# A change to a kernel

A Trainium2 kernel in Tile for eight cores. Each change is traced through the code before it is run; then its result is given, and at the end why.

## The inputs

From the reference program:

~~~python
kernel_name = 'mk_cond_seq_d1_seqx_r4_5a38b0'
_drawn_inputs = setup_float32
def setup_float32(seed: int=0):
    np.random.seed(seed)
    _w = jnp.asarray
    def _rec_inputs():
        import jax
        import jax.numpy as jnp
        _rk = jax.random.key(0)
        x = -0.0003929 + 0.9999 * jax.random.normal(jax.random.fold_in(_rk, 1), (16, 256, 256), jnp.float32)
        _lenS = 256 - jax.random.randint(jax.random.fold_in(_rk, 7), (16,), 0, max(1, 256 // 4) + 1, jnp.int32)
        _lenS2 = 256 - jax.random.randint(jax.random.fold_in(_rk, 8), (16,), 0, max(1, 256 // 4) + 1, jnp.int32)
        cond_256 = -0.0209273 + 1.04763 * jax.random.normal(jax.random.fold_in(_rk, 11), (16, 64), jnp.float32)
        return (x, cond_256)
    x, cond_256 = _rec_inputs()
    def _L0_cond_setup():
        import jax, jax.numpy as jnp
        import numpy as np
        EPS = 1e-06
        def act_quant(x):
            scale = 127.0 / jnp.clip(jnp.max(jnp.abs(x), axis=-1, keepdims=True), 1e-05, None)
            return jnp.clip(jnp.round(x * scale), -128.0, 127.0) / scale
        def weight_quant(w):
            scale = 1.0 / jnp.clip(jnp.mean(jnp.abs(w)), 1e-05, None)
            return jnp.clip(jnp.round(w * scale), -1.0, 1.0) / scale
        key = jax.random.key(0)
        k0, k1, k2, k3, k4 = jax.random.split(key, 5)
        B, S, D, FF, C = (4, 1024, 256, 1024, 64)
        return {'x': jax.random.normal(k0, (B, S, D), jnp.float32), 'cond': jax.random.normal(k1, (B, C), jnp.float32), 'norm_w': jax.random.normal(k2, (D, C), jnp.float32) * 0.02, 'up_w': jax.random.normal(k3, (2 * FF, D), jnp.float32) * 0.02, 'down_w': jax.random.normal(k4, (D, FF), jnp.float32) * 0.02}
    _L0_cond_all = _L0_cond_setup()
    _L0_cond_in = {k: v for k, v in _L0_cond_all.items() if k in ('norm_w', 'up_w', 'down_w')}
    del _L0_cond_all
    return {'x': x, 'cond_256': cond_256, 'L0_cond_norm_w': _L0_cond_in['norm_w'], 'L0_cond_up_w': _L0_cond_in['up_w'], 'L0_cond_down_w': _L0_cond_in['down_w']}
def setup_float32(seed=0):
    import zlib
    import numpy as np
    out = dict(_drawn_inputs(seed))
    spreads = {}
    factors = {'cond_256': 8.0, 'L0_cond_norm_w': 8.0}
    for name, (base, spread) in spreads.items():
        noise = np.random.default_rng([zlib.crc32(name.encode()), seed]).standard_normal(out[name].shape)
        drawn = base * np.exp(spread * noise) if base else spread * noise
        out[name] = jnp.asarray(drawn.astype(out[name].dtype))
    for name, factor in factors.items():
        out[name] = (out[name] * factor).astype(out[name].dtype)
    return out
def setup_inputs():
    return {k: jnp.asarray(v).astype(jnp.bfloat16) for k, v in setup_float32(0).items()}
~~~

## The kernel

This version passes the check below.

~~~python
import contextlib
import concourse.bass as bass
import concourse.tile as tile
from concourse import mybir
from concourse.libnrt import PhysicalAddress, logical_to_physical_core_id
from concourse.masks import make_identity
from concourse.replica_groups import get_dma_mask_from_physical
BF16 = mybir.dt.bfloat16
FP16 = mybir.dt.float16
FP32 = mybir.dt.float32
ACT = mybir.ActivationFunctionType
ALU = mybir.AluOpType
AX = mybir.AxisListType
CORES = 8
NT = 4
OFF = 1536.0
def input_shard_spec():
    eight = ("core_a", "core_b", "hbm")
    return {"x": (eight, None, None), "cond_256": (eight, None)}
def kernel(tc, ins, outs):
    nc = tc.nc
    E = mybir.EngineType
    x, cond = ins["x"], ins["cond_256"]
    norm_w, up_w, down_w = ins["L0_cond_norm_w"], ins["L0_cond_up_w"], ins["L0_cond_down_w"]
    out_v = outs[0][:, :, :].rearrange("(r b) (p k) d -> b k p r d", r=CORES, p=128)
    with (
        tc.sbuf_pool(name="const", bufs=1) as cp,
        tc.sbuf_pool(name="work", bufs=1) as wp,
        tc.psum_pool(name="pt", bufs=2) as pt,
        tc.psum_pool(name="pu", bufs=4) as pu,
        tc.psum_pool(name="py", bufs=2) as py,
        contextlib.ExitStack() as stack,
    ):
        def const(name, shape, dt=FP32):
            return cp.tile([128] + shape, dt, name=name)
        groups = [((1, 4), (4, 8))] * (NT - 1) + [((1, 4), (4, 6), (6, 8))]
        slot = {(j, g): i for i, (j, g) in enumerate((j, g) for j in range(NT) for g in groups[j])}
        recv = {
            (j, (lo, hi)): const(f"recv{j}{lo}", [hi - lo, 256], BF16) for j, (lo, hi) in slot
        }
        shared = {key: r[:] for key, r in recv.items()}
        own = [const(f"own{b}", [2, 256], BF16) for b in range(2)]
        out_sb = [own[j // 2][:, j % 2, :] for j in range(NT)]
        x_sb = const("x_sb", [2, 2, 256], BF16)
        nw_sb = const("nw_sb", [2, 64], BF16)
        cd_sb = const("cd_sb", [2, 64], BF16)
        upT = {f0: const(f"upT{f0}", [2, 512], BF16) for f0 in (0, 4, 8, 12)}
        dnT = const("dnT", [8, 256], BF16)
        zero = const("zero", [512], BF16)
        id_b = const("id_b", [128], BF16)
        ones = const("ones", [128])
        nhalf = const("nhalf", [1])
        noff = const("noff", [1])
        warm = const("warm", [1])
        prod = const("prod", [64])
        sc = {(dt, b): const(f"sc{dt}{b}", [1]) for dt in range(2) for b in range(2)}
        hT = {(dt, b): const(f"hT{dt}{b}", [2, 128], BF16) for dt in range(2) for b in range(2)}
        ssq = [const(f"ssq{j}", [1]) for j in range(NT)]
        junk = const("junk", [256], BF16)
        ms = [const(f"ms{j}", [1]) for j in range(NT)]
        rstd = [const(f"rstd{j}", [2]) for j in range(2)]
        fl2 = [const(f"fl{b}", [2]) for b in range(2)]
        fl = [fl2[j // 2][:, j % 2 : j % 2 + 1] for j in range(NT)]
        cap = [const(f"cap{j}", [1]) for j in range(NT)]
        vs = {(3, 0): const("vs30", [512])}
        asum = const("asum", [1])
        absw = [const(f"absw{h}", [4, 256], BF16) for h in range(2)]
        ones_b = const("ones_b", [1], BF16)
        mean = const("mean", [1])
        wsc = const("wsc", [1])
        ta = [const(f"ta{h}", [4, 256], FP16) for h in range(2)]
        wqT = [const(f"wqT{h}", [4, 256], FP16) for h in range(2)]
        id_h = const("id_h", [128], FP16)
        cut = (2, 3)
        hq = [const(f"hq{j}", [1025 + (j in cut)], BF16) for j in range(NT)]
        sq = [const(f"sq{j}", [1]) for j in range(NT)]
        qo = [const(f"qo{j}", [1024], FP16) for j in range(NT)]
        bm = [const(f"bm{j}", [1]) for j in range(NT)]
        rr = const("rr", [1])
        dx = const("dx", [128], BF16)
        rb = [const(f"rb{j}", [1]) for j in range(NT)]
        u2 = [const(f"u{b}", [2]) for b in range(2)]
        u = [u2[j // 2][:, j % 2 : j % 2 + 1] for j in range(NT)]
        inv = [const(f"inv{j}", [1]) for j in range(NT)]
        qT = [[const(f"qT{j}{h}", [4, 128], FP16) for h in range(2)] for j in range(NT)]
        psx, pvg, gg, psy = {}, {}, {}, {}
        def load_up(f0):
            nc.sync.dma_start_transpose(upT[f0][:], up_w[f0 * 128 : f0 * 128 + 512, :])
        def load_dn():
            nc.sync.dma_start_transpose(dnT[:], down_w[:, :])
        def warm_mm(n):
            pw = py.tile([128, 512], FP32, name="pw", tag="y")
            for _ in range(n):
                nc.tensor.matmul(pw[:], zero[:, 0:128], zero[:], start=True, stop=True)
        def square(j):
            nc.scalar.activation(
                junk[:], x_sb[:, j // 2, j % 2, :], ACT.Square, accum_out=ssq[j][:]
            )
        in_t = ((2, 0, "g"), (2, 0, "v"), (0, 1, "v"), (1, 1, "v"))
        def up_half(j, ch, which):
            pool, tag = (pt, "t") if (j, ch, which) in in_t else (pu, "u")
            ps = pool.tile([128, 512], FP32, name="p" + which, tag=tag)
            pvg[j, ch, which] = ps
            f0 = 4 * ch + (8 if which == "g" else 0)
            for dt in range(2):
                nc.tensor.matmul(
                    ps[:], hT[dt, j // 2][:, j % 2, :], upT[f0][:, dt, :],
                    start=dt == 0, stop=dt == 1,
                )
        def up_first(which):
            f0 = 8 if which == "g" else 0
            for i in range(2):
                pool, tag = (pu, "u") if which == "g" else (py, "y")
                ps = pool.tile([128, 256], FP32, name="p" + which, tag=tag)
                pvg[0, i, which, 0] = ps
                for dt in range(2):
                    nc.tensor.matmul(
                        ps[:], hT[dt, 0][:, 0, :], upT[f0][:, dt, i * 256 : i * 256 + 256],
                        start=dt == 0, stop=dt == 1,
                    )
        def gelu_first(i):
            g = wp.tile([128, 256], FP32, name="g", tag=f"g00{i}")
            gg[0, i, 0] = g
            nc.scalar.activation(g[:], pvg[0, i, "g", 0][:], ACT.Gelu, scale=rstd[0][:, 0:1])
        def mult_first(i):
            nc.vector.tensor_tensor(
                hq[0][:, i * 256 : i * 256 + 256], pvg[0, i, "v", 0][:], gg[0, i, 0][:], ALU.mult
            )
        def up_mm(j, ch):
            up_half(j, ch, "g")
            up_half(j, ch, "v")
        def gelu(j, ch):
            g = wp.tile([128, 512], vs[j, ch].dtype if (j, ch) in vs else FP32, name="g", tag=f"g{j}{ch}")
            gg[j, ch] = g
            nc.scalar.activation(g[:], pvg[j, ch, "g"][:], ACT.Gelu, scale=rstd[j // 2][:, j % 2 : j % 2 + 1])
        def mult(j, ch):
            v = vs[j, ch] if (j, ch) in vs else pvg[j, ch, "v"]
            nc.vector.tensor_tensor(
                hq[j][:, ch * 512 : (ch + 1) * 512], v[:], gg[j, ch][:], ALU.mult
            )
        def copy_v(j, ch):
            nc.scalar.activation(vs[j, ch][:], pvg[j, ch, "v"][:], ACT.Copy)
        def mult_p(j, ch):
            nc.gpsimd.tensor_tensor(
                hq[j][:, ch * 512 : (ch + 1) * 512], vs[j, ch][:], gg[j, ch][:], ALU.mult
            )
        def absmax(j, ch, part=0):
            width = 256 if j in cut else 512
            with nc.allow_low_precision(reason="a maximum of bf16 values is a bf16 value"):
                nc.vector.tensor_reduce(
                    bm[j][:] if ch else hq[j][:, 1024 + part : 1025 + part],
                    hq[j][:, 512:] if ch else hq[j][:, part * 256 : part * 256 + width],
                    AX.X, ALU.max, apply_absolute_value=True,
                )
        def s_rcp(j):
            nc.vector.reciprocal(rb[j][:], bm[j][:])
        def s_s(j, eng=nc.vector):
            eng.tensor_scalar(sq[j][:], rb[j][:], 127.0, cap[j][:], ALU.mult, ALU.min)
        def s_inv(j):
            nc.vector.scalar_tensor_tensor(
                inv[j][:], bm[j][:], fl[j][:], u[j][:], ALU.max, ALU.mult
            )
        def quant(j, h, eng):
            cols = slice(h * 512, (h + 1) * 512)
            eng.tensor_scalar(qo[j][:, cols], hq[j][:, cols], sq[j][:], OFF, ALU.mult, ALU.add)
        def trans_q(j, h):
            pool, tag = (pt, "t") if j < 2 else (pu, "u")
            pq = pool.tile([128, 4, 128], FP32, name="pq", tag=tag)
            for k in range(4):
                f = h * 4 + k
                nc.tensor.matmul(
                    pq[:, k, :], qo[j][:, f * 128 : (f + 1) * 128], id_h[:],
                    start=True, stop=True,
                )
            return pq
        def evac_a(j, h, pq, lo=0, hi=4):
            nc.scalar.activation(qT[j][h][:, lo:hi, :], pq[:, lo:hi, :], ACT.Copy, bias=-OFF)
        def evac_v(j, h, pq, lo=0, hi=4):
            nc.vector.tensor_scalar_add(qT[j][h][:, lo:hi, :], pq[:, lo:hi, :], -OFF)
        started = set()
        def y_mm(j, lhsT, rhs, stop):
            if j not in started:
                psy[j] = py.tile([128, 256], FP32, name="ps_y", tag="y")
            nc.tensor.matmul(psy[j][:], lhsT, rhs, start=j not in started, stop=stop)
            started.add(j)
        def y_half(j, h, stop=False, ks=range(4)):
            for k in ks:
                y_mm(j, qT[j][h][:, k, :], wqT[h][:, k, :], stop and k == 3)
        def fin(j):
            nc.vector.scalar_tensor_tensor(
                out_sb[j][:], psy[j][:], inv[j][:], x_sb[:, j // 2, j % 2, :], ALU.mult, ALU.add
            )
        def mk_u(j):
            if j == 1:
                nc.vector.tensor_scalar(u[j][:], fl[j][:], wsc[:], 1e5, ALU.mult, ALU.mult)
            else:
                nc.vector.tensor_scalar(
                    u[j][:], rstd[j // 2][:, j % 2 : j % 2 + 1], mean[:], 1 / 127.0, ALU.mult, ALU.mult
                )
        def s_r():
            nc.vector.tensor_tensor(rr[:].bitcast(BF16)[:, 1:2], sq[1][:], u[1][:], ALU.mult)
        def s_rinv():
            nc.vector.reciprocal(inv[1][:], rr[:])
        def mk_dx():
            nc.gpsimd.tensor_scalar(dx[:], id_b[:], rr[:], 1.0, ALU.mult, ALU.mult)
        def y_x(j, stop=False):
            y_mm(j, dx[:], x_sb[:, j // 2, j % 2, :], stop)
        def fin_a(j):
            nc.scalar.activation(own[j // 2][:, j % 2, :], psy[j][:], ACT.Copy, scale=inv[j][:])
        def mk_rstd(j):
            nc.vector.tensor_scalar(ms[j][:], ssq[j][:], 1.0 / 256.0, 1e-6, ALU.mult, ALU.add)
            nc.gpsimd.tensor_tensor(rstd[j // 2][:, j % 2 : j % 2 + 1], ms[j][:], nhalf[:], ALU.pow)
        def mk_floor(j):
            nc.gpsimd.tensor_scalar(
                fl[j][:], ms[j][:], rstd[j // 2][:, j % 2 : j % 2 + 1], 1e-5, ALU.mult, ALU.mult
            )
        def mk_cap(j):
            nc.gpsimd.tensor_scalar(
                cap[j][:], rstd[j // 2][:, j % 2 : j % 2 + 1], 127e5, 1.0, ALU.mult, ALU.mult
            )
        def scale_col(dt, b):
            nc.vector.tensor_tensor_reduce(
                prod[:], nw_sb[:, dt, :], cd_sb[:, b, :], 1.0, 1.0, ALU.mult, ALU.add,
                sc[dt, b][:],
            )
        def scale_x(dt, b):
            nc.vector.tensor_scalar_mul(hT[dt, b][:], psx[b][:, dt], sc[dt, b][:])
        def trans_x(b):
            ps = pt.tile([128, 2, 2, 128], BF16, name="psx", tag="t")
            psx[b] = ps
            for dt in range(2):
                for k in range(2):
                    nc.tensor.transpose(
                        ps[:, dt, k, :], x_sb[:, b, k, dt * 128 : (dt + 1) * 128], id_b[:]
                    )
        def abs_dve(h):
            nc.vector.tensor_scalar(
                absw[h][:].bitcast(mybir.dt.uint32),
                dnT[:, 4 * h : 4 * h + 4, :].bitcast(mybir.dt.uint32),
                0x7FFF7FFF, None, ALU.bitwise_and,
            )
        def abs_pe():
            ps = py.tile([128, 1], FP32, name="ps_a", tag="y")
            for i in range(16):
                c = i % 2 * 128
                nc.tensor.matmul(
                    ps[:], absw[i // 8][:, i // 2 % 4, c : c + 128], ones_b[:],
                    start=i == 0, stop=i == 15,
                )
            return ps
        def mean_abs(ps):
            nc.vector.tensor_copy(out=asum[:], in_=ps[:])
            ps_m = py.tile([128, 1], FP32, name="ps_m", tag="y")
            nc.tensor.matmul(ps_m[:], ones[:], asum[:], start=True, stop=True)
            return ps_m
        def mk_mean(ps_m):
            nc.vector.tensor_scalar(mean[:], ps_m[:], 1.0 / 262144.0, 1e-5, ALU.mult, ALU.max)
        def mk_wsc():
            nc.vector.reciprocal(wsc[:], mean[:])
        def ternary_a(h, eng):
            eng.tensor_scalar(
                ta[h][:], dnT[:, h * 4 : h * 4 + 4, :], wsc[:], OFF, ALU.mult, ALU.add
            )
        def ternary_b(h):
            nc.scalar.activation(wqT[h][:], ta[h][:], ACT.Sign, bias=noff[:])
        def gather(j):
            for arm in tc.SwitchCoreId([E.Pool, E.SP], n=128):
                base = arm.logical - arm.logical % 8
                rank = arm.logical % 8
                phys = [
                    logical_to_physical_core_id(base + r, arm.node_id_4, trn_type="TRN2")
                    for r in range(8)
                ]
                masks = [get_dma_mask_from_physical(p, phys[0]) for p in phys]
                if rank == 0:
                    if j == 0:
                        cc.wait_entry_barrier(synchronizes=list(shared.values()))
                    b, k = j // 2, j % 2
                    if k == 1:
                        nc.gpsimd.dma_start(out=out_v[b, :, :, 0, :].rearrange("k p d -> p k d"), in_=own[b][:])
                    for lo, hi in groups[j]:
                        recvd = recv[j, (lo, hi)]
                        inc = sum(m.bit_count() for m in masks[lo:hi])
                        cc.wait_inc(cc.sems[slot[j, (lo, hi)]], inc, acquire=[shared[j, (lo, hi)]])
                        nc.sync.dma_start(
                            out=out_v[b, k, :, lo:hi, :], in_=recvd[:]
                        )
                else:
                    pa = PhysicalAddress.from_phys(phys[0], node_id=arm.node_id_4)
                    to = next(g for g in groups[j] if g[0] <= rank < g[1])
                    cc.remote_dma(
                        recv[j, to][:, rank - to[0], :], out_sb[j][:],
                        remote_sem=cc.sems[slot[j, to]], pid=pa.pnc, routing_id=pa.rid,
                        dma_engine_mask=masks[rank], local_sem=cc.sems[len(slot)],
                    )
                    if j == NT - 1:
                        cc.wait_inc(
                            cc.sems[len(slot)], NT * masks[rank].bit_count(),
                            acquire_for_writing=[o[:] for o in out_sb], block_collective=True,
                        )
        with tc.manual_schedule(engines={E.PE, E.Activation, E.DVE, E.SP, E.Pool}):
            nc.sync.dma_start(
                out=x_sb[:], in_=x[:, :, :].rearrange("b (p k) d -> p b k d", p=128)
            )
            nc.scalar.dma_start(out=cd_sb[:], in_=cond[:, :].partition_broadcast(128))
            nc.gpsimd.dma_start(out=nw_sb[:], in_=norm_w[:, :].rearrange("(t p) c -> p t c", p=128))
            load_up(8)
            load_up(0)
            load_dn()
            load_up(12)
            load_up(4)
            nc.vector.memzero(zero[:])
            nc.vector.memset(warm[:], 0.0)
            nc.scalar.activation(warm[:], warm[:], ACT.Gelu)
            make_identity(nc, id_b[:])
            nc.vector.memset(nhalf[:], -0.5)
            nc.vector.memset(ones_b[:], 1.0)
            nc.vector.memset(rr[:], 0.0)
            nc.vector.memset(noff[:], -OFF)
            nc.vector.memset(ones[:], 1.0)
            nc.vector.tensor_copy(out=id_h[:], in_=id_b[:])
            warm_mm(5)
            trans_x(0)
            trans_x(1)
            warm_mm(1)
            square(0)
            scale_col(0, 0)
            mk_rstd(0)
            scale_col(1, 0)
            scale_x(0, 0)
            scale_x(1, 0)
            square(1)
            mk_rstd(1)
            scale_col(0, 1)
            scale_col(1, 1)
            scale_x(0, 1)
            scale_x(1, 1)
            square(2)
            mk_rstd(2)
            square(3)
            mk_rstd(3)
            up_first("g")
            gelu_first(0)
            gelu_first(1)
            up_first("v")
            mult_first(0)
            mult_first(1)
            up_mm(1, 0)
            gelu(1, 0)
            up_mm(2, 0)
            gelu(2, 0)
            absmax(0, 0)
            mult(1, 0)
            up_mm(3, 0)
            gelu(3, 0)
            for j in range(4):
                mk_floor(j)
            for j in range(4):
                mk_cap(j)
            abs_dve(0)
            abs_dve(1)
            mult(2, 0)
            copy_v(3, 0)
            mult_p(3, 0)
            ps_a = abs_pe()
            up_half(0, 1, "g")
            gelu(0, 1)
            ps_m = mean_abs(ps_a)
            absmax(1, 0)
            mk_mean(ps_m)
            up_half(0, 1, "v")
            up_half(1, 1, "g")
            gelu(1, 1)
            up_half(2, 1, "g")
            up_half(1, 1, "v")
            up_half(2, 1, "v")
            absmax(2, 0, 0)
            mk_wsc()
            ternary_a(0, nc.gpsimd)
            mult(0, 1)
            ternary_a(1, nc.gpsimd)
            cc = stack.enter_context(
                tc.collective(
                    replica_groups=[list(range(CORES))],
                    shared_outs=list(shared.values()),
                    sems=len(slot) + 1,
                )
            )
            gelu(2, 1)
            ternary_b(0)
            ternary_b(1)
            absmax(0, 1)
            mk_u(0)
            s_rcp(0)
            absmax(2, 0, 1)
            s_s(0)
            mult(1, 1)
            quant(0, 0, nc.gpsimd)
            quant(0, 1, nc.gpsimd)
            absmax(1, 1)
            mk_u(1)
            s_rcp(1)
            s_s(1, nc.gpsimd)
            mult(2, 1)
            absmax(3, 0, 0)
            absmax(2, 1)
            s_r()
            s_rcp(2)
            absmax(3, 0, 1)
            s_inv(0)
            s_rinv()
            up_mm(3, 1)
            pq = [trans_q(0, 0), trans_q(0, 1)]
            evac_a(0, 0, pq[0])
            evac_a(0, 1, pq[1])
            y_half(0, 0)
            gelu(3, 1)
            quant(1, 0, nc.gpsimd)
            quant(1, 1, nc.gpsimd)
            s_s(2, nc.gpsimd)
            quant(2, 0, nc.gpsimd)
            mk_dx()
            quant(2, 1, nc.gpsimd)
            pq10 = trans_q(1, 0)
            evac_a(1, 0, pq10)
            y_half(0, 1, True)
            pq11 = trans_q(1, 1)
            evac_a(1, 1, pq11)
            mult(3, 1)
            fin(0)
            gather(0)
            absmax(3, 1)
            y_half(1, 0)
            pq20 = trans_q(2, 0)
            y_half(1, 1)
            y_x(1, True)
            pq21 = trans_q(2, 1)
            evac_a(2, 0, pq20)
            fin_a(1)
            gather(1)
            evac_a(2, 1, pq21)
            mk_u(2)
            s_rcp(3)
            mk_u(3)
            s_s(3)
            s_inv(2)
            quant(3, 0, nc.vector)
            quant(3, 1, nc.vector)
            s_inv(3)
            y_half(2, 0)
            pq = [trans_q(3, 0), trans_q(3, 1)]
            y_half(2, 1, True)
            evac_a(3, 0, pq[0], 0, 2)
            evac_a(3, 0, pq[0], 2, 4)
            evac_v(3, 1, pq[1])
            fin(2)
            gather(2)
            y_half(3, 0)
            y_half(3, 1, True)
            fin(3)
            gather(3)
~~~

## The check

Each version is built for the chip and then run in the instruction-level simulator with its race detector on. The run must end, and the outputs must be finite and agree with the reference within bounds. A version can fail by a data race, a semaphore race, a deadlock, NaN or inf, wrong values, a read of memory that it has not written, or a refusal by the build. The simulator fills memory that was never written with NaN and refuses most reads of bytes that still belong to an earlier tile. Tile gives a tile its slot at its first write; tiles of one tag take their slots in the order in which the code first writes them, while other ready work may be reordered; a deadlock over slots is found when the kernel is built.

## Change 1, to the kernel above

~~~diff
--- before.py
+++ after.py
@@ -97,16 +97,19 @@
                 junk[:], x_sb[:, j // 2, j % 2, :], ACT.Square, accum_out=ssq[j][:]
             )
         in_t = ((2, 0, "g"), (2, 0, "v"), (0, 1, "v"), (1, 1, "v"))
-        def up_half(j, ch, which):
+        def up_half(j, ch, which, dts=(0, 1)):
+            f0 = 4 * ch + (8 if which == "g" else 0)
+            if dts[0] == 0:
+                up_tile(j, ch, which)
+            for dt in dts:
+                nc.tensor.matmul(
+                    pvg[j, ch, which][:], hT[dt, j // 2][:, j % 2, :], upT[f0][:, dt, :],
+                    start=dt == 0, stop=dt == 1,
+                )
+        def up_tile(j, ch, which):
             pool, tag = (pt, "t") if (j, ch, which) in in_t else (pu, "u")
             ps = pool.tile([128, 512], FP32, name="p" + which, tag=tag)
             pvg[j, ch, which] = ps
-            f0 = 4 * ch + (8 if which == "g" else 0)
-            for dt in range(2):
-                nc.tensor.matmul(
-                    ps[:], hT[dt, j // 2][:, j % 2, :], upT[f0][:, dt, :],
-                    start=dt == 0, stop=dt == 1,
-                )
         def up_first(which):
             f0 = 8 if which == "g" else 0
             for i in range(2):
@@ -248,8 +251,9 @@
                     start=i == 0, stop=i == 15,
                 )
             return ps
-        def mean_abs(ps):
+        def mk_asum(ps):
             nc.vector.tensor_copy(out=asum[:], in_=ps[:])
+        def mean_abs():
             ps_m = py.tile([128, 1], FP32, name="ps_m", tag="y")
             nc.tensor.matmul(ps_m[:], ones[:], asum[:], start=True, stop=True)
             return ps_m
@@ -365,11 +369,13 @@
             ps_a = abs_pe()
             up_half(0, 1, "g")
             gelu(0, 1)
-            ps_m = mean_abs(ps_a)
+            mk_asum(ps_a)
+            up_half(1, 1, "g", (0,))
+            ps_m = mean_abs()
             absmax(1, 0)
             mk_mean(ps_m)
             up_half(0, 1, "v")
-            up_half(1, 1, "g")
+            up_half(1, 1, "g", (1,))
             gelu(1, 1)
             up_half(2, 1, "g")
             up_half(1, 1, "v")
@@ -377,7 +383,9 @@
             absmax(2, 0, 0)
             mk_wsc()
             ternary_a(0, nc.gpsimd)
+            mk_u(3)
             mult(0, 1)
+            mk_u(2)
             ternary_a(1, nc.gpsimd)
             cc = stack.enter_context(
                 tc.collective(
@@ -397,6 +405,7 @@
             mult(1, 1)
             quant(0, 0, nc.gpsimd)
             quant(0, 1, nc.gpsimd)
+            s_inv(0)
             absmax(1, 1)
             mk_u(1)
             s_rcp(1)
@@ -407,8 +416,6 @@
             s_r()
             s_rcp(2)
             absmax(3, 0, 1)
-            s_inv(0)
-            s_rinv()
             up_mm(3, 1)
             pq = [trans_q(0, 0), trans_q(0, 1)]
             evac_a(0, 0, pq[0])
@@ -422,7 +429,8 @@
             mk_dx()
             quant(2, 1, nc.gpsimd)
             pq10 = trans_q(1, 0)
-            evac_a(1, 0, pq10)
+            evac_a(1, 0, pq10, 0, 2)
+            evac_a(1, 0, pq10, 2, 4)
             y_half(0, 1, True)
             pq11 = trans_q(1, 1)
             evac_a(1, 1, pq11)
@@ -439,14 +447,13 @@
             fin_a(1)
             gather(1)
             evac_a(2, 1, pq21)
-            mk_u(2)
+            s_rinv()
             s_rcp(3)
-            mk_u(3)
+            s_inv(2)
             s_s(3)
-            s_inv(2)
+            s_inv(3)
             quant(3, 0, nc.vector)
             quant(3, 1, nc.vector)
-            s_inv(3)
             y_half(2, 0)
             pq = [trans_q(3, 0), trans_q(3, 1)]
             y_half(2, 1, True)
~~~

### Trace

1. The diff, hunk by hunk.
 - `up_half` gains `dts=(0, 1)`. The tile creation moves into `up_tile`, called when `dts[0] == 0`. Pools pu/"u" and pt/"t" are unchanged.
 - `mean_abs(ps)` splits into `mk_asum(ps)` (DVE copy into `asum`) and `mean_abs()` (PE matmul into `ps_m`, tag "y").
 - `up_half(1, 1, "g", (0,))` now stands before `mean_abs()`, and `(1,)` stands where the whole call stood.
 - `mk_u(3)` and `mk_u(2)` move up beside `ternary_a`; they write `u2[1]`.
 - `s_inv(0)` moves up, after `quant(0, 1, ...)`; it writes `inv[0]`.
 - `s_inv(0)` and `s_rinv()` are removed before `up_mm(3, 1)`.
 - `evac_a(1, 0, pq10)` becomes two halves, 0:2 and 2:4.
 - After `evac_a(2, 1, pq21)`: `s_rinv()` enters, `mk_u(2)` and `mk_u(3)` leave, and `s_inv(2)` and `s_inv(3)` move earlier.

2. Split `up_half`. For the default `(0, 1)`, `dts[0] == 0` creates the tile, then dt=0 runs with start=True, stop=False, and dt=1 with start=False, stop=True, as before. `up_tile` is defined after `up_half` in the source but before any call, so the name resolves. For `(1, 1, "g", (1,))`, `pvg[1, 1, "g"]` already holds the tile made by the `(0,)` call. Does anything between the two halves clear the open group's written-bits? Between them PE runs `ps_m` (pool py) and `up_half(0, 1, "v")` (in `in_t`, pool pt). Each tile has its own bank, and a start flag clears bits only within its own 2 KiB bank, as the Trainium skill's PSUM page states. The sum of the two dt products survives.

3. Slots of tag "u" (four). The order of first writes is g00, g01, (1,0,g), (1,0,v), (3,0,g), (3,0,v), (0,1,g), (1,1,g), (2,1,g), (2,1,v), and so on. The new call keeps (1,1,g) eighth. Could its earlier position block PE for ever? It needs the slot of an older tile, (1,0,v) being the fourth, which is read last by `mult(1, 0)`. That DVE instruction stands before `abs_dve(0)`, whose output PE has already consumed in `abs_pe`. The slot is obtainable without anything that PE has yet to do, so no cycle forms here.

4. `mk_asum` and `mean_abs`. `asum` is written by `tensor_copy(out=asum[:], in_=ps[:])` before the matmul reads it, in code order, on different engines, with the dependency recorded through the tile. Its tag "y" order is still `ps_a`, then `ps_m`. The DVE order is `mk_asum`, `absmax(1, 0)`, `mk_mean`, and PE reaches `ps_m` without needing either of the last two. Nothing is wrong in this place.

5. `mk_u(3)` and `mk_u(2)` earlier. They read `rstd[1]` columns 1 and 0, written by `mk_rstd(3)` and `mk_rstd(2)` on Pool near the start, and `mean`, written by `mk_mean(ps_m)` above. They write `u2[1][:, 1:2]` and `u2[1][:, 0:1]`, whose only readers are `s_inv(3)` and `s_inv(2)`. Every operand has a writer before it.

6. `s_inv(0)` earlier. It reads `bm[0]` (from `absmax(0, 1)`), `fl[0]` (from `mk_floor(0)`) and `u[0]` (from `mk_u(0)`); all three stand above. It writes `inv[0]`, read by `fin(0)` later. Closed by the line `mk_u(0)` after `absmax(0, 1)`.

7. `s_rinv()` moved. It is the DVE line `nc.vector.reciprocal(inv[1][:], rr[:])`. Its input `rr` is ready, since `s_r()` remains in place. The question is who reads `inv[1]`, and whether that read still follows this write. The reader is `fin_a(1)`:
 `nc.scalar.activation(own[j // 2][:, j % 2, :], psy[j][:], ACT.Copy, scale=inv[j][:])`, with j = 1.
 The new order of the tail is `evac_a(2, 0, pq20)`, `fin_a(1)`, `gather(1)`, `evac_a(2, 1, pq21)`, `s_rinv()`. The read now precedes the write by three calls.

8. Does another line write `inv[1]` first? The writers of `inv` are `s_inv(j)` and `s_rinv`. `s_inv` is called for 0, 2 and 3 only, and no memset or DMA touches `inv`. `inv[1]` is its own tile, `inv1`, in a bufs=1 pool, so no neighbour's write fills it. Hence at `fin_a(1)` the tile `inv1` has never been written.

9. Could the later write still run first? Dependencies come from the order in which the code issues accesses: a read followed by a write gives only write-after-read, so `s_rinv` is made to wait for `fin_a(1)`. The block is under `manual_schedule` with Activation and DVE listed. No read-after-write edge exists, and none can arise from a write traced afterwards. The scale operand of `fin_a(1)` is therefore 128 values of unwritten SBUF on every schedule, on all eight cores. If those bytes were let through they would be NaN and go into `own[0][:, 1, :]`, then out through `gather(1)`; but the offence is the read itself.

10. The remaining places. `evac_a(1, 0, pq10, 0, 2)` and `(…, 2, 4)` together cover the four blocks of `qT[1][0]` that `y_half(1, 0)` reads, both halves on ACT. `s_inv(2)` reads `bm[2]`, `fl[2]` and the early `u[2]`, all present. `s_inv(3)` comes after `absmax(3, 1)`, which wrote `bm[3]`, and after `mk_u(3)`; `fin(3)` still follows. `s_s(3)` follows `s_rcp(3)`. `gather` and its semaphore counts are untouched.

11. Weighing. The split accumulation, slot order and moved `u` and `inv[0]` values hold. One fault remains and it is certain: `fin_a(1)` takes `inv[1]` before its only writer, `s_rinv()`. Since that tile has no write ahead of the read, the first failure expected is a read of never-written memory, reported either when the tile is read without a slot or contents, or at the ACT instruction. NaN in the output would be the downstream sign of the same fault.

Verdict before the run: it reads memory that it has not written, or goes out of bounds (chance of passing: 3 in 100).

### Result

The version read memory that it had not written, or went out of bounds.

~~~text
concourse.bass_interp.WorkerFailure: Worker process crashed during simulation: 1 (exit code 1), 2 (exit code 1), 3 (exit code 1), 4 (exit code 1), 5 (exit code 1), 6 (exit code 1), 7 (exit code 1), 8 (exit code 1)
Worker 1 raised RuntimeError: Attempt to read data for sbuf tensor inv1_197 (id: 94) accessed memory that's uninitialized
(The other workers' errors are in this exception's `raised`, and on stderr.)
~~~

## Trying a fix

Steps 7 to 9 found this fault: Worker 1's uninitialized `inv1_197` (id 94) is the scale of `fin_a(1)`. A repair must issue `s_rinv()` before that read; directly before it suffices, because no DVE instruction lies between there and its new place, so the change's DVE order survives.

~~~diff
--- before.py
+++ after.py
@@ -445,8 +445,8 @@
             pq21 = trans_q(2, 1)
             evac_a(2, 0, pq20)
+            s_rinv()
             fin_a(1)
             gather(1)
             evac_a(2, 1, pq21)
-            s_rinv()
             s_rcp(3)
             s_inv(2)
~~~

`inv[1]` now has its writer before its reader, so the ACT instruction waits for the DVE reciprocal. DVE reaches it after `fin(0)` and `absmax(3, 1)`, which need only PE and ACT work issued before `fin_a(1)`, so no cycle is expected. No tile or count is added. The remaining risk is a second fault hidden by the crash, perhaps around the split accumulation of `up_half(1, 1, "g")`, but its bank is its own and the slot order is unchanged. Chance of passing: 93 in 100.

The patched version passed the check.

The run confirms that the read of `inv[1]` is ordered after its write; a chip run was not made. The patch cures the fault and gives up no part of the DVE order. Any place between `s_r()` and `fin_a(1)` would also serve. The forecast's "need only PE and ACT work" is false: `fin(0)` also depends on Pool's `quant(0, 0, nc.gpsimd)` and `quant(0, 1, nc.gpsimd)`, both issued earlier. No run tested the other hunks alone.

## Why change 1 failed

Dependencies follow the order in which the code issues accesses, so a reader gets a read-after-write edge only from a write issued above it. In the first passing kernel the call of `s_rinv()` before `up_mm(3, 1)` gave `fin_a(1)` that edge; the change issued it below `fin_a(1)`, and no other line writes `inv[1]`.

A chip would be harmed too: ScalarE would scale `psy[1]` by whatever bytes SBUF held, and `gather(1)` would send the product out. That was not run.

The trace in hindsight. The verdict was right. Steps 7 to 9 decided it, and the count in step 7 holds: `gather(1)`, `evac_a(2, 1, pq21)`, then `s_rinv()` third.

Step 3 holds too. By `in_t` its list omits nothing before (1,1,g), which is the eighth tile of tag "u". With four slots, at least four of the seven earlier tiles must be free before it. The first four are read last by `gelu_first(0)`, `gelu_first(1)`, `gelu(1, 0)` and `mult(1, 0)`; the last of these stands before `abs_dve(0)` on DVE, whose output PE takes in `abs_pe` before it reaches (1,1,g).

The patched version keeps the split group and the moved `mk_u` and `s_inv` calls and passed, which agrees with the trace where it cleared them.

To carry over. When a change moves a call that writes a tile, find every reader that is meant to take the value it writes, and check that the call still stands above the first of them in issue order.
